# A change to a kernel

A Trainium2 kernel in raw Bass. Each change is traced through the code before it is run; then its result is given, and at the end why.

## The inputs

From the reference program:

~~~python
kernel_name = 'mk_seq_preln_d2_jaxref_r8_a4e663'
~~~

The reference program's inputs, by name, type and shape:

~~~text
L0_attn_x: float32 [4, 512, 512]
L0_attn_attn_qkvw: float32 [512, 1536]
L0_attn_attn_qkvb: float32 [1536]
L0_attn_attn_ow: float32 [512, 512]
L0_attn_attn_ob: float32 [512]
L0_ffn_q_scales: float32 [512, 16]
L0_ffn_q_vals: int32 [512, 16, 32]
L0_ffn_bias: float32 [512]
L1_attn_wq: float32 [512, 512]
L1_attn_wk: float32 [512, 512]
L1_attn_wv: float32 [512, 512]
L1_attn_wo: float32 [512, 512]
L1_ffn_k0: bool [512, 512]
L1_ffn_s0: float32 []
L1_ffn_k1: bool [512, 512]
L1_ffn_s1: float32 []
L1_ffn_k2: bool [512, 512]
L1_ffn_s2: float32 []
~~~

## The kernel

This version passes the check below. Parts that the changes do not touch are left out, as marked.

~~~python
from contextlib import ExitStack
import numpy as np
import concourse.bass as bass
from concourse import mybir
B, T, C = 4, 512, 512
HEADS = 32
HD = C // HEADS
P = 128
KT = C // P
QT = T // P
TILES = B * QT
GROUPS = B * KT
GH = P // HD
QH = 4
PARTS = 3
NEG = -1e30
SCALE = HD ** -0.5
EPS = 1e-5
EXC = round(C * 0.8)
INH = 0.8 / (1.0 - 0.8)
BLOCKS = ((0, 3), (3, 2), (5, 1))
QK_ROWS = HD * 6
MAX_ROWS = QK_ROWS + PARTS
ALU = mybir.AluOpType
ACT = mybir.ActivationFunctionType
F32 = mybir.dt.float32
F32R = mybir.dt.float32r
BF16 = mybir.dt.bfloat16
# ... lines 29 to 44 stand in the diff
    c[:, NSIN:NSIN + QT] = -np.sin(pos)
    w = np.where(np.arange(C) < EXC, 1.0, -INH).astype(np.float32).reshape(KT, P).T
    c[:, SGN_MUL:SGN_MUL + KT] = 2.0 * w
    c[:, SGN_ADD:SGN_ADD + KT] = -w
    return c
def wait(eng, sem, value):
    if not (isinstance(value, int) and value <= 0):
        eng.wait_ge(sem, value)
def gated_wait(dve, gate, sem, value):
    dve.wait_ge(sem, value)
    dve.memset(gate[:, :], 0.0)
class Memory:
    def __init__(self, nc, ctx, tag, side="left"):
        self.nc, self.ctx, self.tag, self.side, self.sems = nc, ctx, tag, side, []
    def sb(self, name, shape, dt=F32):
        return self.ctx.enter_context(self.nc.sbuf_tensor(f"{self.tag}_{name}", shape, dt, side=self.side))
    def bank(self, name):
        return self.ctx.enter_context(self.nc.psum_tensor(f"{self.tag}_{name}", [P, 512], F32))
    def sem(self, name):
        s = self.ctx.enter_context(self.nc.semaphore(f"{self.tag}_{name}"))
        self.sems.append(s)
        return s
    def clear_sems(self):
        with self.nc.Block() as block:
            @block.sync
            def _(sp):
                for s in self.sems:
                    sp.sem_clear(s)
def three_pass(pe, out, lhs_hi, lhs_lo, rhs_hi, rhs_lo, first, last):
    pe.matmul(out, lhs_hi, rhs_hi, start=first, stop=False)
    pe.matmul(out, lhs_hi, rhs_lo, start=False, stop=False)
    return pe.matmul(out, lhs_lo, rhs_hi, start=False, stop=last)
def over_batches(eng, tile):
    for qt in range(QT):
        tile(0, qt, True, True)
    with eng.Fori(1, B - 1) as b:
        for qt in range(QT):
            tile(b, qt, True, True)
    for qt in range(QT):
        tile(B - 1, qt, qt < QT - 1, qt < QT - 2)
def before(b, kt):
    return (b, kt - 1) if kt else (b - 1, QT - 1)
class QkvWeights:
    def __init__(self, nc, stack, layer, side):
        m = Memory(nc, stack, f"qkv{layer}", side)
        self.hi = m.sb("w_hi", [P, 3, KT, C], F32R)
        self.lo = m.sb("w_lo", [P, 3, KT, C], F32R)
def pre_phase(nc, layer, io, X, V, parts_dram, parts_out, const, weights):
    rope = layer == 1
    W3 = 3 * C
    w_hi, w_lo = weights.hi, weights.lo
    with ExitStack() as ctx:
        m = Memory(nc, ctx, f"pre{layer}")
        if not rope:
            w_raw = m.sb("w_raw", [P, 2, KT, C])
            bias = m.sb("bias", [P, W3])
        eps = m.sb("eps", [P, 1])
        gate = m.sb("gate", [P, 1])
        xn = m.sb("xn", [P, 2, C])
        xT_hi = m.sb("xT_hi", [P, 2, C], F32R)
        xT_lo = m.sb("xT_lo", [P, 2, C], F32R)
        stats = m.sb("stats", [P, 2, 6])
        mean_var = m.sb("mean_var", [P, 2, 2])
        std = m.sb("std", [P, 2, 1])
        rstd = m.sb("rstd", [P, 2, 1])
        qk = m.sb("qk", [P, 2, 2, C])
        turned = m.sb("turned", [P, 2, C])
        rest = m.sb("rest", [P, 2, C])
        parts = m.sb("parts", [P, 2, 2, PARTS, KT, 2 * P], BF16)
        xT_bank = m.bank("xT")
        out_bank = [m.bank(n) for n in ("q", "k", "v")]
        qkT_bank = [m.bank("qT"), m.bank("kT")]
        w_in = [m.sem(f"w_in{i}") for i in range(2)]
        bias_in, x_in = m.sem("bias_in"), m.sem("x_in")
        eps_set, w_hi_done, w_lo_done = m.sem("eps_set"), m.sem("w_hi_done"), m.sem("w_lo_done")
        ln_step, std_done, xn_done = m.sem("ln_step"), m.sem("std_done"), m.sem("xn_done")
        xT_done, xh_done, xl_done = m.sem("xT_done"), m.sem("xh_done"), m.sem("xl_done")
        mm_done = [m.sem(f"mm_{n}") for n in "qkv"]
        turn_done = [m.sem(f"turn_{n}") for n in "qk"]
        ev_done = [m.sem(f"evac_{n}") for n in "qkv"]
# ... lines 125 to 135 left out
        with nc.Block() as block:
            @block.sync
            def _(sp):
                if not rope:
# ... lines 140 to 148 left out
                    sp.dma_start(const[:, :], io["consts"]).then_inc(const_in, 16)
# ... lines 150 to 156 left out
                with sp.Fori(0, B) as b:
                    for pair in range(2):
                        for n in range(2):
                            sp.wait_ge(l_done[n], 4 * b + 2 * pair + 2)
                            for part in range(PARTS):
                                dst = parts_dram[bass.ds(4 * b, KT), n, part, :, pair * 256:pair * 256 + 256]
                                sp.dma_start(dst.rearrange("g p t -> p g t"), parts[:, pair, n, part, :, :])\
# ... lines 164 to 167 left out
            def _(act):
# ... lines 169 to 175 left out
                def turn(j, kt, n):
                    if rope:
                        act.wait_ge(mm_done[n], j + 1)
                        act.activation(turned[:, n, :], out_bank[n][:, :], ACT.Copy,
                                       scale=const[:, COS + kt:COS + kt + 1]).then_inc(turn_done[n], 1)
# ... lines 181 to 193 left out
                def tile(b, kt, xt, ln):
# ... lines 195 to 198 left out
                    if not (isinstance(j, int) and j == 0):
# ... lines 200 to 224 left out
            def _(dve):
                dve.memset(eps[:, :], EPS).then_inc(eps_set, 1)
                def ln(j, par):
# ... lines 228 to 236 left out
                    dve.tensor_scalar(xn[:, par, :], xtile(j), mean_var[:, par, 0:1], rstd[:, par, 0:1],
                                      ALU.subtract, ALU.mult).then_inc(xn_done, 1)
# ... lines 239 to 242 left out
                def evacuate(b, kt, n):
# ... lines 244 to 246 left out
                    if n == 2:
                        dve.tensor_tensor(vslice(b, kt), out_bank[2][:, :].rearrange("p (g c) -> p g c", g=KT),
                                          bias[:, 2 * C:3 * C].rearrange("p (g c) -> p g c", g=KT), ALU.add)\
                           .then_inc(ev_done[2], 1)
                    elif not rope:
                        dve.tensor_tensor(qk[:, n, par, :], out_bank[n][:, :], bias[:, n * C:(n + 1) * C], ALU.add)\
                           .then_inc(ev_done[n], 1)
                    else:
# ... lines 255 to 258 left out
                        dve.scalar_tensor_tensor(o[:, 0, :], x[:, 1, :], const[:, NSIN + kt:NSIN + kt + 1],
                                                 t[:, 0, :], ALU.mult, ALU.add)
                        dve.scalar_tensor_tensor(o[:, 1, :], x[:, 0, :], const[:, SIN + kt:SIN + kt + 1],
                                                 t[:, 1, :], ALU.mult, ALU.add).then_inc(ev_done[n], 1)
# ... lines 263 to 272 left out
                def tile(b, kt, next_x, next_ln):
# ... lines 274 to 277 left out
                    if not (isinstance(j, int) and j == 0):
# ... lines 279 to 291 left out
                            dve.tensor_tensor(w_lo[:, n, k, :], w_raw[:, n % 2, k, :], w_hi[:, n, k, :], ALU.subtract)\
                               .then_inc(w_lo_done, 1)
                        if n == 1:
                            ln(1, 1)
                else:
                    ln(1, 1)
                if not rope:
                    dve.wait_ge(const_in, 16)
                    dve.wait_ge(bias_in, 16)
                over_batches(dve, tile)
                split(B - 1, QT - 1, 1)
            @block.tensor
            def _(pe):
                ident = const[:, IDENT:IDENT + P]
                def x_transpose(j, par):
                    pe.wait_ge(xn_done, j + 1)
                    wait(pe, xl_done, j)
                    for k in range(KT):
                        t = pe.transpose(xT_bank[:, k * P:(k + 1) * P], xn[:, par, k * P:(k + 1) * P], ident)
                    t.then_inc(xT_done, 1)
                def project(j, par, n):
                    wait(pe, ev_done[n], j)
                    for k in range(KT):
                        if not rope and isinstance(j, int) and j == 0:
                            pe.wait_ge(w_lo_done, KT * n + k + 1)
                        mm = three_pass(pe, out_bank[n][:, :], xT_hi[:, par, k * P:(k + 1) * P],
                                        xT_lo[:, par, k * P:(k + 1) * P], w_hi[:, n, k, :],
                                        w_lo[:, n, k, :], k == 0, k == KT - 1)
                    mm.then_inc(mm_done[n], 1)
                def qk_transpose(j, par, n):
                    pe.wait_ge(ev_done[n], j + 1)
                    wait(pe, r_done[n], j)
                    for g in range(KT):
                        t = pe.transpose(qkT_bank[n][:, g * P:(g + 1) * P], qk[:, n, par, g * P:(g + 1) * P], ident)
                    t.then_inc(qkT_done[n], 1)
                def tile(b, kt, next_x, _):
                    j, par = 4 * b + kt, kt % 2
                    first = isinstance(j, int) and j == 0
                    pe.wait_ge(xl_done, j + 1)
                    project(j, par, 0)
                    if next_x:
                        x_transpose(j + 1, 1 - par)
                    if not first:
                        qk_transpose(j - 1, 1 - par, 1)
                    project(j, par, 1)
                    project(j, par, 2)
                    qk_transpose(j, par, 0)
                if not rope:
                    pe.wait_ge(const_in, 16)
                x_transpose(0, 0)
                over_batches(pe, tile)
                qk_transpose(TILES - 1, (TILES - 1) % 2, 1)
        m.clear_sems()
def split_by_pool(pool, hi, lo, raw, step, n):
    pool.tensor_scalar(hi, raw, 1.0, None, ALU.mult).then_inc(step, 1)
    pool.wait_ge(step, n + 1)
    pool.tensor_tensor(lo, raw, hi, ALU.subtract).then_inc(step, 1)
    pool.wait_ge(step, n + 2)
def token_tile(heads, b, qt):
    return heads[:, bass.ds(b * (QT * C), QT * C)].rearrange("p (g q c) -> p g q c", g=KT, q=QT)[:, :, qt, :]
class Post0Weights:
    def __init__(self, nc, stack):
        m = Memory(nc, stack, "post0w")
        self.hi = m.sb("w_hi", [P, 2, KT, C], F32R)
        self.lo = m.sb("w_lo", [P, 2, KT, C], F32R)
        self.bias = m.sb("bias", [P, 2, C])
        self.a_tile = m.sb("a_tile", [P, 2, C])
    def stage(self, m):
        self.raw = m.sb("w_raw", [P, 2, KT, C])
        self.codes = m.sb("codes", [P, KT, C], I32)
        self.scales = m.sb("scales", [P, KT, C])
        self.w_in = [m.sem(f"w_in{i}") for i in range(3)]
        self.step, self.bias_added = m.sem("w_step"), m.sem("bias_added")
    def load(self, sp, io):
        sp.dma_start(self.raw[:, 0, :, :], io["L0_attn_attn_ow"].rearrange("(k p) n -> p k n", p=P)).then_inc(self.w_in[0], 16)
        sp.dma_start(self.codes[:, :, :], io["L0_ffn_q_vals"].rearrange("(k p) n -> p k n", p=P)).then_inc(self.w_in[1], 16)
        for k in range(KT):
            for s in range(4):
                sp.dma_start(self.scales[32 * s:32 * s + 32, k, :],
                             io["L0_ffn_q_scales"][4 * k + s:4 * k + s + 1, :].to_broadcast([32, C]))\
# ... lines 372 to 390 stand in the diff
        pool.tensor_tensor(x, x, self.bias[:, 0, :], ALU.add)
class Post1Weights:
    def __init__(self, nc, stack):
        m = Memory(nc, stack, "post1w")
        self.hi = m.sb("w_hi", [P, KT, C], F32R)
        self.lo = m.sb("w_lo", [P, KT, C], F32R)
        self.signs = m.sb("signs", [P, 3, KT, C], F32R)
        self.s_in = m.sb("s_in", [P, 3])
        self.s2x = m.sb("s2x", [P, 3])
        self.a_tile = m.sb("a_tile", [P, 2, C])
    def stage(self, m):
        self.raw = m.sb("w_raw", [P, KT, C])
        self.bits = m.sb("bits", [P, 3, KT, C], U8)
        self.w_in = [m.sem(f"w_in{i}") for i in range(2)]
        self.step = m.sem("w_step")
    def load(self, sp, io):
        sp.dma_start(self.raw[:, :, :], io["L1_attn_wo"].rearrange("(k p) n -> p k n", p=P)).then_inc(self.w_in[0], 16)
        for n in range(3):
# ... lines 409 to 425 stand in the diff
    SPAN = 1 if causal else 2
    with ExitStack() as stack:
        m = Memory(nc, stack, f"att{layer}", "right")
        q_rows = m.sb("q_rows", [P, 4, QH, T], BF16)
        k_rows = m.sb("k_rows", [P, 4, QH, T], BF16)
        v_group = m.sb("v_group", [P, 2, QT, GH, 2 * HD])
        probs = m.sb("probs", [P, 2, QH, T])
        row_max = m.sb("row_max", [P, 2, QT, QH])
        max_rest = m.sb("max_rest", [P, QT, QH])
        zeros = m.sb("zeros", [P, QT, QH])
        max_parts = m.sb("max_parts", [P, QT, PARTS, QH], BF16)
        max_rows = m.sb("max_rows", [PARTS * QH, 2, T], BF16)
# ... lines 438 to 444 stand in the diff
        else:
            s_banks = stack.enter_context(nc.psum_tensor(f"att{layer}_s", [P, QT, 512], F32))
            s_bank = [s_banks[:, qt, :] for qt in range(QT)]
        S_ORDER = (0, 2, 1, 3) if causal else (0, 1, 2, 3)
        def with_bank(i):
            return max(i + 1, 2) if causal else i - i % SPAN + SPAN
        ST_BANKS = 3 if causal else 2
        st_bank = [m.bank(f"st{i}") for i in range(ST_BANKS)]
        o_bank = m.bank("o")
        t_bank = m.bank("t")
        t_half = t_bank[:, :].bitcast(BF16)
        consts_set, ones_set = m.sem("consts_set"), m.sem("ones_set")
        qk_in = [m.sem(f"qk_in{i}") for i in range(4)]
        s_tile, s_max = m.sem("s_tile"), m.sem("s_max")
# ... lines 459 to 465 stand in the diff
        def st_use(s, h):
            slot = 4 * (s % 2) + h
            last = max(i for i in range(slot - 8, slot) if i % 8 % ST_BANKS == slot % ST_BANKS)
            return st_bank[slot % ST_BANKS], slot - last
        def loads(t, par):
            return 8 * QK_DMAS * (t - par) + 16 * QK_DMAS
        post.stage(m)
        a_in = m.sem("a_in")
        with nc.Block() as block:
            def over_groups(eng, group, head, tail):
                for t in range(head):
                    group(t, t % 2)
                pairs = (GROUPS - head - tail) // 2
                with eng.Fori(0, pairs) as i:
                    group(2 * i + head, head % 2)
                    group(2 * i + head + 1, (head + 1) % 2)
                for t in range(head + 2 * pairs, GROUPS):
                    group(t, t % 2)
            @block.sync
            def _(sp):
                def load(t, par, quad):
                    buf = 2 * par + quad
                    for k_part, (at, count) in enumerate(BLOCKS):
                        for rows, n in ((q_rows, 0), (k_rows, 1)):
                            for i in range(count):
                                src = parts_dram[bass.ds(t, 1), n, k_part if n else i, quad * 64:quad * 64 + 64, :]
                                sp.dma_start(rows[(at + i) * HD:(at + i + 1) * HD, buf, :, :],
                                             src.rearrange("o (h d) t -> d (o h) t", d=HD)).then_inc(qk_in[buf], 16)
                def place_max(v, par, quad):
                    sp.wait_ge(max_copied, v + 1)
                    for part in range(PARTS):
                        sp.dma_start(q_rows[QK_ROWS + part:QK_ROWS + part + 1, 2 * par + quad, :, :],
                                     max_rows[part * QH:(part + 1) * QH, quad, :]).then_inc(max_in[quad], 16)
                def group(t, par):
                    static = isinstance(t, int)
                    place_max(2 * t + 1, par, 1)
                    if not static or t + 2 < GROUPS:
                        sp.wait_ge(st_tile, 16 * (2 * t + 1))
                        load(t + 2, par, 0)
                    if not static or t + 1 < GROUPS:
                        place_max(2 * t + 2, 1 - par, 0)
                    if not static or t + 2 < GROUPS:
                        sp.wait_ge(st_tile, 16 * (2 * t + 2))
                        load(t + 2, par, 1)
                for t in range(2):
                    for quad in range(2):
                        load(t, t, quad)
                for pair in range(2):
                    sp.wait_ge(parts_out[pair], B * 96)
                place_max(0, 0, 0)
                post.load(sp, io)
                over_groups(sp, group, 1, 3)
                sp.wait_ge(ctx_done, 2 * KT)
                for qt in range(2):
                    sp.dma_start(post.a_tile[:, qt, :].rearrange("p (g c) -> p g c", g=KT),
                                 token_tile(heads, 0, qt)).then_inc(a_in, 16)
                sp.wait_ge(a_in, 32)
            @block.gpsimd
            def _(pool):
                for par in range(2):
                    pool.memset(v_group[:, par, :, :, :], 1.0).then_inc(ones_set, 1)
                for buf in range(4):
                    pool.wait_ge(ones_set, 2 + buf)
                    pool.memset(k_rows[QK_ROWS:MAX_ROWS, buf, :, :], -1.0).then_inc(ones_set, 1)
                pool.wait_ge(ones_set, 6)
                pool.memset(zeros[:, :, :], 0.0).then_inc(ones_set, 1)
                pool.wait_ge(ones_set, 7)
                def max_split(v, quad):
                    pool.wait_ge(s_max, 16 * (v + 1))
                    wait(pool, maxT_done, v)
                    pool.tensor_tensor(max_parts[:, :, 0, :], row_max[:, quad, :, :], zeros[:, :, :], ALU.add)\
                        .then_inc(part_step, 1)
                    pool.wait_ge(part_step, 3 * v + 1)
                    pool.tensor_tensor(max_rest[:, :, :], row_max[:, quad, :, :], max_parts[:, :, 0, :], ALU.subtract)\
                        .then_inc(part_step, 1)
                    pool.wait_ge(part_step, 3 * v + 2)
                    pool.tensor_tensor(max_parts[:, :, 1, :], max_rest[:, :, :], zeros[:, :, :], ALU.add)\
                        .then_inc(part_step, 1)
                    pool.wait_ge(part_step, 3 * v + 3)
                    pool.tensor_tensor(max_parts[:, :, 2, :], max_rest[:, :, :], max_parts[:, :, 1, :], ALU.subtract)\
                        .then_inc(parts_ready, 1)
                def group(t, par):
                    wait(pool, pv_done, STEPS * (t - 1))
                    src = heads[:, bass.ds(t * C, C)].rearrange("p (k h d) -> p k h d", k=QT, h=GH)
# ... lines 550 to 570 stand in the diff
                        dve.wait_ge(s_tile, 16 * v + 4 * h + with_bank(i))
                        src = s_bank[qt] if causal else s_banks[:, qt:qt + SPAN, :]
                        dve.reduce_max(row_max[:, quad, qt:qt + SPAN, h:h + 1], src, AX_X)\
                           .then_inc(s_max, SPAN)
                def normalize(v, t, quad):
                    dve.wait_ge(oT_done, v + 1)
                    o = t_bank[:, :].rearrange("p (q h d) -> p q h d", q=QT, h=QH)
                    dve.reciprocal(sums[:, :, :], o[:, :, :, HD]).then_inc(sums_done, 1)
                    dve.wait_ge(sums_done, v + 1)
                    dst = heads[:, bass.ds(t * C, C)].rearrange("p (q c) -> p q c", q=QT)
                    dst = dst[:, :, quad * 64:quad * 64 + 64].rearrange("p q (h d) -> p q h d", h=QH)
                    inv = sums[:, :, :].unsqueeze(3).to_broadcast([P, QT, QH, HD])
                    dve.tensor_tensor(dst, o[:, :, :, 0:HD], inv, ALU.mult).then_inc(ctx_done, 1)
                def group(t, par):
                    static = isinstance(t, int)
                    for s in range(STEPS):
                        if not static or t + 1 < GROUPS:
                            head_max(2 * t + 2 + s // QH, s // QH, s % QH)
                        if s == 2 and not (static and t == 0):
                            normalize(2 * t - 1, t - 1, 1)
                        if s == 6:
                            normalize(2 * t, t, 0)
                for s in range(STEPS):
                    head_max(s // QH, s // QH, s % QH)
                over_groups(dve, group, 1, 1)
                normalize(2 * GROUPS - 1, GROUPS - 1, 1)
            @block.scalar
            def _(act):
                def copy_max(v, quad):
                    act.wait_ge(maxT_done, v + 1)
                    act.activation(max_rows[:, quad, :], t_half[0:PARTS * QH, 0:T], ACT.Copy).then_inc(max_copied, 1)
                def copy_out(v, step):
                    act.wait_ge(pv_done, step + 1)
                    act.activation(o_rows[:, :], o_bank[:, :], ACT.Copy).then_inc(o_copied, 1)
                def group(t, par):
                    first = isinstance(t, int) and t == 0
                    last = isinstance(t, int) and t + 1 == GROUPS
                    for s in range(STEPS):
                        k = s % QT
                        q0 = k * P if causal else 0
                        for h in range(QH):
                            act.wait_ge(st_tile, 4 * STEPS * t + 4 * s + h + 1)
                            act.activation(probs[:, s % 2, h, q0:T], st_use(s, h)[0][:, q0:T], ACT.Exp, scale=SCALE)\
                               .then_inc(exp_done, 1)
                            if s == 1 and h == 0 and not first:
                                copy_out(2 * t - 1, STEPS * t - 1)
                            if s == 2 and h == 0:
                                copy_max(2 * t + 1, 1)
                            if s == 5 and h == 0:
                                copy_out(2 * t, STEPS * t + 3)
                            if s == 6 and h == 0 and not last:
                                copy_max(2 * t + 2, 0)
                copy_max(0, 0)
                over_groups(act, group, 1, 1)
                copy_out(2 * GROUPS - 1, STEPS * GROUPS - 1)
            @block.tensor
            def _(pe):
                pe.wait_ge(consts_set, 2)
                def score_tile(v, buf, h, i):
                    qt = S_ORDER[i]
                    n = (qt + 1) * P if causal else T
                    wait(pe, s_max, 16 * v + 4 * h - QT + with_bank(i))
# ... lines 633 to 639 stand in the diff
                    q0 = k * P if causal else 0
# ... lines 641 to 649 stand in the diff
                    q0 = k * P if causal else 0
                    step = STEPS * t + s
# ... lines 652 to 658 stand in the diff
                    mm.then_inc(pv_done, 1)
                def max_transpose(v):
                    pe.wait_ge(parts_ready, v + 1)
                    wait(pe, max_copied, v)
                    wait(pe, ctx_done, v - 2)
                    for qt in range(QT):
                        t = pe.transpose(t_half[0:PARTS * QH, qt * P:(qt + 1) * P],
                                         max_parts[:, qt, :, :], identb[:, :])
                    t.then_inc(maxT_done, 1)
                def out_transpose(v, maxima):
                    pe.wait_ge(o_copied, v + 1)
                    pe.wait_ge(max_copied, maxima)
                    wait(pe, ctx_done, v)
                    for qt in range(QT):
                        t = pe.transpose(t_bank[:, qt * P:(qt + 1) * P], o_rows[:, qt * P:(qt + 1) * P],
                                         const[:, IDENT:IDENT + P])
                    t.then_inc(oT_done, 1)
                def group(t, par):
                    first = isinstance(t, int) and t == 0
                    last = isinstance(t, int) and t + 1 == GROUPS
                    for s in range(STEPS):
                        quad = s // QT
                        if s % QT == 0:
                            if not last:
                                pe.wait_ge(qk_in[2 * (1 - par) + quad], loads(t + 1, 1 - par))
                            pe.wait_ge(max_in[quad], 16 * PARTS * (t + 1))
                        for h in range(ST_BANKS):
                            shifted_tile(t, s, 2 * par + quad, h)
                        if not last:
                            for i in range(QT):
                                score_tile(2 * t + 2 + quad, 2 * (1 - par) + quad, s % QT, i)
                        for h in range(ST_BANKS, QH):
                            shifted_tile(t, s, 2 * par + quad, h)
                        if s > 0:
                            weigh(t, par, s - 1)
                        elif not first:
                            weigh(t - 1, 1 - par, STEPS - 1)
                        if s == 1:
                            max_transpose(2 * t + 1)
                        if s == 2 and not first:
                            out_transpose(2 * t - 1, 2 * t + 2)
                        if s == 5 and not last:
                            max_transpose(2 * t + 2)
                        if s == 6:
                            out_transpose(2 * t, 2 * t + 2 if last else 2 * t + 3)
                for quad in range(2):
                    pe.wait_ge(qk_in[quad], loads(0, 0))
                    for h in range(QH):
                        for i in range(QT):
                            score_tile(quad, quad, h, i)
                pe.wait_ge(ones_set, 6)
                max_transpose(0)
                over_groups(pe, group, 1, 1)
                weigh(GROUPS - 1, 1, STEPS - 1)
                out_transpose(2 * GROUPS - 1, 2 * GROUPS)
        m.clear_sems()
def fetch_outputs(sp, heads, a_tile, b, qt, a_in, aT_done):
    j = QT * b + qt
    wait(sp, aT_done, j - 1)
    sp.dma_start(a_tile[:, qt % 2, :].rearrange("p (g c) -> p g c", g=KT), token_tile(heads, b, qt))\
      .then_inc(a_in[qt % 2], 16)
def outputs_in(b, qt):
    return 16 * (b * (QT // 2) + qt // 2)
def low_part(dve, out, bank, high):
    return dve.tensor_tensor(out, bank, high, ALU.subtract)
def post0_phase(nc, io, X, heads, const, weights, qkv):
    w_hi, w_lo, bias, a_tile = weights.hi, weights.lo, weights.bias, weights.a_tile
    with ExitStack() as stack:
        m = Memory(nc, stack, "post0")
        eps = m.sb("eps", [P, 1])
        gate = m.sb("gate", [P, 1])
        aT_hi = m.sb("aT_hi", [P, 2, C], F32R)
        aT_lo = m.sb("aT_lo", [P, 2, C], F32R)
        xT_hi = m.sb("xT_hi", [P, 2, C], F32R)
        xT_lo = m.sb("xT_lo", [P, 2, C], F32R)
        xn = m.sb("xn", [P, 2, C])
        stats = m.sb("stats", [P, 6])
        mean_var = m.sb("mean_var", [P, 2])
        std = m.sb("std", [P, 1])
        rstd = m.sb("rstd", [P, 1])
        next_raw = m.sb("next_raw", [P, 2, KT, C])
        aT_bank, xT_bank = m.bank("aT"), m.bank("xT")
        o_bank = [m.bank(f"o{i}") for i in range(2)]
        f_bank = [m.bank(f"f{i}") for i in range(2)]
# ... lines 743 to 751 left out
        with nc.Block() as block:
            @block.sync
            def _(sp):
# ... lines 755 to 758 left out
                def tile(b, qt, one, two):
                    if two:
                        fetch_outputs(sp, heads, a_tile, b + (qt + 2) // QT, (qt + 2) % QT, a_in, aT_done)
                    if isinstance(b, int) and b == B - 1 and qt == 0:
# ... lines 763 to 767 left out
            def _(pool):
                def next_high(n):
                    pool.wait_ge(next_in, 16 * (n + 1))
                    pool.tensor_scalar(qkv.hi[:, n, :, :], next_raw[:, n % 2, :, :], 1.0, None, ALU.mult)\
                        .then_inc(next_split, 1)
                def next_low(n):
                    pool.wait_ge(next_split, 2 * n + 1)
                    pool.tensor_tensor(qkv.lo[:, n, :, :], next_raw[:, n % 2, :, :], qkv.hi[:, n, :, :], ALU.subtract)\
                        .then_inc(next_split, 1)
                def tile(b, qt, one, two):
                    j = QT * b + qt
                    pool.wait_ge(xn_done, j + 1)
                    pool.tensor_tensor(xtile(j), xtile(j), bias[:, 1, :], ALU.add).then_inc(bias_added, 1)
                    if isinstance(b, int) and b == 0:
# ... lines 782 to 787 left out
                    if isinstance(b, int) and b == B - 1:
# ... lines 789 to 796 left out
            def _(act):
                def high(out, bank, ready, j, done):
                    act.wait_ge(ready, j + 1)
                    act.activation(out, bank, ACT.Copy).then_inc(done, 1)
# ... lines 801 to 818 left out
            def _(dve):
# ... lines 820 to 823 left out
                def attended(j, par):
                    dve.wait_ge(o_done, j + 1)
                    dve.tensor_tensor(xtile(j), o_bank[par][:, :], xtile(j), ALU.add).then_inc(o_read, 1)
# ... lines 827 to 830 left out
                def normalized(j, par):
# ... lines 832 to 835 left out
                    dve.tensor_scalar(xn[:, par, :], xtile(j), mean_var[:, 0:1], rstd[:, 0:1],
                                      ALU.subtract, ALU.mult).then_inc(xn_done, 1)
                def final(j, par):
                    dve.wait_ge(bias_added, j + 1)
                    dve.wait_ge(f_done, j + 1)
                    dve.tensor_tensor(xtile(j), f_bank[par][:, :], xtile(j), ALU.add).then_inc(x_final, 1)
                def tile(b, qt, one, two):
# ... lines 843 to 851 left out
                    if not (isinstance(j, int) and j == 0):
# ... lines 853 to 860 left out
            def _(pe):
                ident = const[:, IDENT:IDENT + P]
# ... lines 863 to 874 left out
                def product(bank, hi, lo, w, done):
                    for k in range(KT):
                        mm = three_pass(pe, bank[:, :], hi[:, k * P:(k + 1) * P], lo[:, k * P:(k + 1) * P],
                                        w_hi[:, w, k, :], w_lo[:, w, k, :], k == 0, k == KT - 1)
                    mm.then_inc(done, 1)
# ... lines 880 to 887 left out
                def tile(b, qt, one, two):
# ... lines 889 to 894 left out
                    if not (isinstance(j, int) and j == 0):
# ... lines 896 to 902 left out
def post1_phase(nc, X, heads, const, out, weights):
    a_tile, signs, s_in, s2x = weights.a_tile, weights.signs, weights.s_in, weights.s2x
    with ExitStack() as stack:
# ... lines 906 to 910 left out
        act_hi = m.sb("act_hi", [P, 3, KT, T], F32R)
        act_lo = m.sb("act_lo", [P, 3, KT, T], F32R)
        relu = m.sb("relu", [P, KT, T])
# ... lines 914 to 918 left out
        aT_bank = m.bank("aT")
        xT_bank = [m.bank(f"xT{i}") for i in range(2)]
        o_bank = [m.bank(f"o{i}") for i in range(2)]
        h_bank = [m.bank(f"h{i}") for i in range(2)]
# ... lines 923 to 933 left out
        with nc.Block() as block:
# ... lines 935 to 1008 left out
            def _(dve):
# ... lines 1010 to 1013 left out
                def attended(j, par):
                    dve.wait_ge(o_done, j + 1)
                    dve.tensor_tensor(xtile(j), o_bank[par % 2][:, :], xtile(j), ALU.add).then_inc(o_read, 1)
# ... lines 1017 to 1020 left out
                def normalized(j, par):
# ... lines 1022 to 1024 left out
                    dve.tensor_scalar(xn[:, par, :], xtile(j), mean_var[:, 0:1], rstd[:, 0:1],
                                      ALU.subtract, ALU.mult).then_inc(xn_done, 1)
# ... lines 1027 to 1031 left out
                def batch(b, more):
# ... lines 1033 to 1058 left out
                    for qt in range(QT):
                        dve.wait_ge(h_done, BANKS * b + 2 * KT + qt + 1)
                        dve.scalar_tensor_tensor(xtile(QT * b + qt), h_bank[qt % 2][:, :], s_in[:, 2:3],
                                                 xtile(QT * b + qt), ALU.mult, ALU.add).then_inc(x_final, 1)
# ... lines 1063 to 1071 left out
            def _(pe):
                ident = const[:, IDENT:IDENT + P]
# ... lines 1074 to 1079 left out
                def attended(j, par):
                    pe.wait_ge(al_done, j + 1)
                    wait(pe, o_read, j - 1)
                    for k in range(KT):
                        mm = three_pass(pe, o_bank[par][:, :], aT_hi[:, par, k * P:(k + 1) * P],
                                        aT_lo[:, par, k * P:(k + 1) * P], weights.hi[:, k, :], weights.lo[:, k, :],
                                        k == 0, k == KT - 1)
                    mm.then_inc(o_done, 1)
                def bank_free(b, use):
                    if use < 2:
                        wait(pe, x_final, QT * b - 1 + use)
                    elif use < 2 * KT + 2:
# ... lines 1092 to 1094 left out
                def layer(b, n, outputs):
                    for o in outputs:
                        bank_free(b, KT * n + o)
                        for k in range(KT):
                            if n:
                                pe.wait_ge(hl_done, 2 * KT * b + KT * (n - 1) + k + 1)
                            w = signs[:, n, k, o * P:(o + 1) * P]
                            pe.matmul(h_bank[o % 2][:, :], w, act_hi[:, n, k, :], start=(k == 0), stop=False)
                            mm = pe.matmul(h_bank[o % 2][:, :], w, act_lo[:, n, k, :], start=False, stop=(k == KT - 1))
                        mm.then_inc(h_done, 1)
                def last_layer(b):
                    for qt in range(QT):
                        bank_free(b, 2 * KT + qt)
                        for k in range(KT):
                            pe.wait_ge(hl_done, 2 * KT * b + KT + k + 1)
                            w = signs[:, 2, k, :]
                            pe.matmul(h_bank[qt % 2][:, :], act_hi[:, 2, k, qt * P:(qt + 1) * P], w,
                                      start=(k == 0), stop=False)
                            mm = pe.matmul(h_bank[qt % 2][:, :], act_lo[:, 2, k, qt * P:(qt + 1) * P], w,
                                           start=False, stop=(k == KT - 1))
                        mm.then_inc(h_done, 1)
# ... lines 1116 to 1150 left out
def build(nc, io, out, phases=6):
    parts_dram = [nc.dram_tensor(f"qk_parts{i}", [GROUPS, 2, PARTS, P, T], BF16, kind="Internal").ap() for i in range(2)]
    with ExitStack() as ctx:
        m = Memory(nc, ctx, "main")
        X = m.sb("x", [P, TILES * C])
        const = m.sb("const", [P, CONSTS])
        parts_out = [[m.sem(f"parts_out{i}{n}") for n in range(2)] for i in range(2)]
        heads = m.sb("heads", [P, TILES * C])
        with ExitStack() as stack:
            pre_phase(nc, 0, io, X, heads, parts_dram[0], parts_out[0], const, QkvWeights(nc, stack, 0, "right"))
        with ExitStack() as qkv_stack:
            with ExitStack() as stack:
                post = Post0Weights(nc, stack)
                if phases > 1:
                    attention_phase(nc, 0, io, X, heads, parts_dram[0], parts_out[0], const, post)
                qkv = QkvWeights(nc, qkv_stack, 1, "right")
                if phases > 2:
                    post0_phase(nc, io, X, heads, const, post, qkv)
            if phases > 3:
                pre_phase(nc, 1, io, X, heads, parts_dram[1], parts_out[1], const, qkv)
        with ExitStack() as stack:
            post = Post1Weights(nc, stack)
            if phases > 4:
                attention_phase(nc, 1, io, X, heads, parts_dram[1], parts_out[1], const, post)
            if phases > 5:
                post1_phase(nc, X, heads, const, out, post)
TURNED = ("L0_ffn_q_scales", "L0_ffn_q_vals", "L1_attn_wq", "L1_attn_wk", "L1_attn_wv")
ROWS = ("L0_attn_attn_qkvb", "L0_attn_attn_ob", "L0_ffn_bias", "L1_ffn_s0", "L1_ffn_s1", "L1_ffn_s2")
def lay_out(inputs):
    arrays = {}
    for name, a in inputs.items():
        a = np.asarray(a)
        if name in TURNED:
            a = a.reshape(C, -1).T
        elif name == "L1_attn_wo":
            a = a.T
        elif name in ROWS:
            a = a.reshape(1, -1)
        arrays[name] = np.ascontiguousarray(a)
    arrays["consts"] = table_of_constants()
    return arrays
def kernel(**inputs):
# ... lines 1193 to 1198 left out
    out = nc.dram_tensor("out", (B, T, C), F32, kind="ExternalOutput").ap()
# ... lines 1200 to 1202 left out
~~~

## The check

Each version is built for the chip and then run in the instruction-level simulator with its race detector on. The run must end, and the outputs must be finite and agree with the reference within bounds. A version can fail by a data race, a semaphore race, a deadlock, NaN or inf, wrong values, a read of memory that it has not written, or a refusal by the build. The simulator fills memory that was never written with NaN and refuses most reads of bytes that still belong to an earlier tile.

## Change 1, to the kernel above

~~~diff
--- before.py
+++ after.py
@@ -29,16 +29,15 @@
 I32 = mybir.dt.int32
 U8 = mybir.dt.uint8
 AX_X = mybir.AxisListType.X
-IDENT, MASK_S, MASK_ST = 0, P, 2 * P
-COS, SIN, NSIN = 3 * P, 3 * P + QT, 3 * P + 2 * QT
-SGN_MUL, SGN_ADD = 3 * P + 3 * QT, 3 * P + 3 * QT + KT
-CONSTS = 3 * P + 3 * QT + 2 * KT
+IDENT, MASK = 0, P
+COS, SIN, NSIN = 2 * P, 2 * P + QT, 2 * P + 2 * QT
+SGN_MUL, SGN_ADD = 2 * P + 3 * QT, 2 * P + 3 * QT + KT
+CONSTS = 2 * P + 3 * QT + 2 * KT
 def table_of_constants():
     c = np.zeros((P, CONSTS), np.float32)
     r = np.arange(P)
     c[:, IDENT:IDENT + P] = np.eye(P)
-    c[:, MASK_S:MASK_S + P] = np.where(r[None, :] > r[:, None], NEG, 0.0)
-    c[:, MASK_ST:MASK_ST + P] = np.where(r[:, None] > r[None, :], NEG, 0.0)
+    c[:, MASK:MASK + P] = np.where(r[None, :] > r[:, None], NEG, 0.0)
     pos = np.arange(T, dtype=np.float32).reshape(QT, P).T
     c[:, COS:COS + QT] = np.cos(pos)
     c[:, SIN:SIN + QT] = np.sin(pos)
@@ -372,19 +371,19 @@
                   .then_inc(self.w_in[1], 16)
         for n, name in enumerate(("L0_attn_attn_ob", "L0_ffn_bias")):
             sp.dma_start(self.bias[:, n, :], io[name].to_broadcast([P, C])).then_inc(self.w_in[2], 16)
-    def prepare(self, pool, part, const):
-        if part == 0:
+    def prepare(self, pool, t, s, const):
+        if (t, s) == (0, 0):
             pool.wait_ge(self.w_in[0], 16)
             split_by_pool(pool, self.hi[:, 0, :, :], self.lo[:, 0, :, :], self.raw[:, 0, :, :], self.step, 0)
             pool.wait_ge(self.w_in[2], 32)
-        elif part == 1:
+        if (t, s) == (1, 0):
             pool.wait_ge(self.w_in[1], 16 * 17)
             pool.tensor_scalar(self.raw[:, 1, :, :], self.codes[:, :, :], -128.0, None, ALU.add).then_inc(self.step, 1)
             pool.wait_ge(self.step, 3)
             pool.tensor_tensor(self.raw[:, 1, :, :], self.raw[:, 1, :, :], self.scales[:, :, :], ALU.mult)\
                 .then_inc(self.step, 1)
             pool.wait_ge(self.step, 4)
-        else:
+        if (t, s) == (2, 0):
             split_by_pool(pool, self.hi[:, 1, :, :], self.lo[:, 1, :, :], self.raw[:, 1, :, :], self.step, 4)
     def add_bias(self, pool, t, X):
         x = X[:, bass.ds(t * C, C)]
@@ -409,17 +408,19 @@
             sp.dma_start(self.bits[:, n, :, :], io[f"L1_ffn_k{n}"].rearrange("(k p) n -> p k n", p=P))\
               .then_inc(self.w_in[1], 16)
             sp.dma_start(self.s_in[:, n:n + 1], io[f"L1_ffn_s{n}"].to_broadcast([P, 1])).then_inc(self.w_in[1], 16)
-    def prepare(self, pool, part, const):
-        if part == 0:
+    def prepare(self, pool, t, s, const):
+        if t == 0 and s >= KT:
+            k = s - KT
             pool.wait_ge(self.w_in[0], 16)
-            split_by_pool(pool, self.hi[:, :, :], self.lo[:, :, :], self.raw[:, :, :], self.step, 0)
+            split_by_pool(pool, self.hi[:, k, :], self.lo[:, k, :], self.raw[:, k, :], self.step, 2 * k)
+        if t == 1 and s == 0:
             pool.wait_ge(self.w_in[1], 96)
             pool.tensor_scalar(self.s2x[:, :], self.s_in[:, :], 2.0, None, ALU.mult)
-        for n in ((), (0,), (1, 2))[part]:
-            for k in range(KT):
-                mul = const[:, SGN_MUL + k:SGN_MUL + k + 1] if n else 2.0
-                add = const[:, SGN_ADD + k:SGN_ADD + k + 1] if n else -1.0
-                pool.tensor_scalar(self.signs[:, n, k, :], self.bits[:, n, k, :], mul, add, ALU.mult, ALU.add)
+        if t == 1 or (t == 2 and s < KT):
+            n, k = 2 * (t - 1) + s // KT, s % KT
+            mul = const[:, SGN_MUL + k:SGN_MUL + k + 1] if n else 2.0
+            add = const[:, SGN_ADD + k:SGN_ADD + k + 1] if n else -1.0
+            pool.tensor_scalar(self.signs[:, n, k, :], self.bits[:, n, k, :], mul, add, ALU.mult, ALU.add)
 def attention_phase(nc, layer, io, X, heads, parts_dram, parts_out, const, post):
     causal = layer == 1
     STEPS = 2 * QT
@@ -438,7 +439,7 @@
         sums = m.sb("sums", [P, QT, QH])
         o_rows = m.sb("o_rows", [P, T])
         identb = m.sb("identb", [P, P], BF16)
-        maskb = m.sb("maskb", [P, 2, P], BF16)
+        maskb = m.sb("maskb", [P, P], BF16)
         if causal:
             s_wide, s_narrow, s_both = m.bank("s_3"), m.bank("s_1"), m.bank("s_0_2")
             s_bank = [s_both[:, 3 * P:], s_narrow[:, 0:2 * P], s_both[:, 0:3 * P], s_wide[:, :]]
@@ -459,7 +460,7 @@
         part_step, parts_ready, maxT_done = m.sem("part_step"), m.sem("parts_ready"), m.sem("maxT_done")
         max_copied = m.sem("max_copied")
         max_in = [m.sem(f"max_in{i}") for i in range(2)]
-        st_tile, exp_done, pv_done = m.sem("st_tile"), m.sem("exp_done"), m.sem("pv_done")
+        st_tile, exp_done, masked, pv_done = m.sem("st_tile"), m.sem("exp_done"), m.sem("masked"), m.sem("pv_done")
         v_ready, o_copied, oT_done = m.sem("v_ready"), m.sem("o_copied"), m.sem("oT_done")
         sums_done, ctx_done = m.sem("sums_done"), m.sem("ctx_done")
         QK_DMAS = 12
@@ -550,21 +551,26 @@
                     for k in range(QT):
                         copy = pool.tensor_copy(v_group[:, par, k, :, 0:HD], src[:, k, :, :])
                     copy.then_inc(v_ready, 1)
-                    if isinstance(t, int) and t < 3:
-                        post.prepare(pool, t, const)
+                    for s in range(STEPS):
+                        if causal:
+                            pool.wait_ge(exp_done, 4 * STEPS * t + 4 * s + 4)
+                            q0 = s % QT * P
+                            diagonal = probs[:, s % 2, :, q0:q0 + P]
+                            pool.affine_select(diagonal, diagonal, [[0, QH], [1, P]], ALU.is_ge, 0.0, base=0,
+                                               channel_multiplier=-1).then_inc(masked, 1)
+                        if isinstance(t, int) and t < 3:
+                            post.prepare(pool, t, s, const)
+                        if s % QH == QH - 1 and (not isinstance(t, int) or t + 1 < GROUPS):
+                            max_split(2 * t + 2 + s // QH, s // QH)
                     if not causal:
                         post.add_bias(pool, t, X)
-                    if not isinstance(t, int) or t + 1 < GROUPS:
-                        max_split(2 * t + 2, 0)
-                        max_split(2 * t + 3, 1)
                 max_split(0, 0)
                 max_split(1, 1)
                 over_groups(pool, group, 3, 1)
             @block.vector
             def _(dve):
                 dve.tensor_copy(identb[:, :], const[:, IDENT:IDENT + P]).then_inc(consts_set, 1)
-                dve.tensor_copy(maskb[:, :, :], const[:, MASK_S:MASK_S + 2 * P].rearrange("p (a c) -> p a c", a=2))\
-                   .then_inc(consts_set, 1)
+                dve.tensor_copy(maskb[:, :], const[:, MASK:MASK + P]).then_inc(consts_set, 1)
                 def head_max(v, quad, h):
                     for i in range(0, QT, SPAN):
                         qt = S_ORDER[i]
@@ -633,7 +639,7 @@
                     mm = pe.matmul(s_bank[qt], q_rows[0:QK_ROWS, buf, h, qt * P:(qt + 1) * P],
                                    k_rows[0:QK_ROWS, buf, h, 0:n], start=True, stop=not causal)
                     if causal:
-                        mm = pe.matmul(s_bank[qt][:, n - P:n], identb[:, :], maskb[:, 0, :], start=False, stop=True)
+                        mm = pe.matmul(s_bank[qt][:, n - P:n], identb[:, :], maskb[:, :], start=False, stop=True)
                     mm.then_inc(s_tile, 1)
                 def shifted_tile(t, s, buf, h):
                     k = s % QT
@@ -641,9 +647,7 @@
                     bank, back = st_use(s, h)
                     wait(pe, exp_done, 4 * STEPS * t + 4 * s + h - back + 1)
                     mm = pe.matmul(bank[:, q0:T], k_rows[0:MAX_ROWS, buf, h, k * P:(k + 1) * P],
-                                   q_rows[0:MAX_ROWS, buf, h, q0:T], start=True, stop=not causal)
-                    if causal:
-                        mm = pe.matmul(bank[:, q0:q0 + P], identb[:, :], maskb[:, 1, :], start=False, stop=True)
+                                   q_rows[0:MAX_ROWS, buf, h, q0:T], start=True, stop=True)
                     mm.then_inc(st_tile, 1)
                 def weigh(t, par, s):
                     k = s % QT
@@ -652,7 +656,10 @@
                     if k == 0:
                         wait(pe, o_copied, 2 * t + s // QT)
                         pe.wait_ge(v_ready, t + 1)
-                    pe.wait_ge(exp_done, 4 * step + 4)
+                    if causal:
+                        pe.wait_ge(masked, step + 1)
+                    else:
+                        pe.wait_ge(exp_done, 4 * step + 4)
                     for h in range(QH):
                         mm = pe.matmul(o_bank[32 * h:32 * h + 32, q0:T], v_group[:, par, k, s // QT * QH + h, :],
                                        probs[:, s % 2, h, q0:T], start=(k == 0), stop=(k == QT - 1))
~~~

### Trace

1. The hunks in order.
 - Constants: `MASK_S, MASK_ST` become one `MASK`; the later columns and `CONSTS` shift down by P.
 - `Post0Weights.prepare`: signature `(pool, t, s, const)`, with the three parts at (0,0), (1,0), (2,0).
 - `Post1Weights.prepare`: the weight split is per k, and the sign tiles are one per step. It touches `hi`, `lo`, `signs`, `s2x`, `step`.
 - `maskb` shrinks to `[P, P]`.
 - New semaphore `masked`.
 - Pool `group`: a step loop with `affine_select` on `probs`, `prepare`, and `max_split` at s = 3 and 7; `add_bias` stays inside the group.
 - DVE copies one mask. `score_tile` uses `maskb[:, :]`.
 - `shifted_tile` loses its mask matmul.
 - `weigh` waits on `masked` when causal.

2. Constants. P=128, QT=KT=4: IDENT 0..127, MASK 128..255, COS 256, SIN 260, NSIN 264, SGN_MUL 268, SGN_ADD 272, CONSTS 276. The two sign blocks end at 276, so nothing overlaps or spills. `const` is `[P, CONSTS]` and `arrays["consts"]` comes from the same table. The kept mask is NEG where column > row, which is what `maskb[:, 0, :]` held. The DVE still makes two `consts_set` increments, matching `pe.wait_ge(consts_set, 2)`.

3. Which way does the new select cut? In `shifted_tile` the stationary operand is keys k*P.. and the moving operand is queries q0.., so partition p is a key and the column is a query. The affine value is -p + c under `is_ge`: kept where query >= key, else 0.0. The old MASK_ST put NEG where row > column, hence exp 0 in the same places. The pattern `[[0, QH], [1, P]]` matches the shape [128, 4, 128] of `probs[:, s % 2, :, q0:q0 + P]`. For s=7, q0 is 384 and the slice ends at 512. Columns beyond q0+P have every query above every key and need no mask. Each diagonal block k is handled once per quad.

4. Is the operand legal? `probs` is fp32 in SBUF, and GpSimd only lacks PSUM access. The write is in place and element for element. The Trainium skill's GPSIMD page warns that a Pool instruction may read stale bytes that a different core wrote in the previous one; here each core serves its own 16 partitions, and no neighbouring Pool instruction touches `probs`.

5. Could exp overflow before the select? The row max covers only allowed keys, so a masked score may exceed it. exp takes 0.25 × the difference, so inf needs a gap above about 352. q and k are projections of normalised rows with 16 entries per head. The printed lines do not give the weights' size, so this is a small residual risk. A finite large value is replaced, not multiplied, so it leaves no trace in the sum.

6. Who orders ACT writes, the Pool select and PE reads? ACT increments `exp_done` once per head; Pool waits `4 * STEPS * t + 4 * s + 4`. At t=0, s=0 that is 4, at t=7, s=3 it is 240, at t=15, s=7 it is 512: all four heads of that step. Pool increments `masked` once per step; PE waits `step + 1`: 1, 60, 128. Pool runs all 16 groups (3 static, 6 pairs from `2 * i + 3`, then t=15), so 128 is reached. The off-diagonal ACT writes reach PE through the same chain.

7. May exp of step s+2 overwrite the slot while Pool or PE uses it? ACT waits only on `st_tile`. PE issues `weigh(s)` in its step s+1, before any `shifted_tile` of step s+2, and the Trainium skill's TensorE page says matmuls complete in program order. So `st_tile` of s+2 implies weigh(s), which implies `masked` of s. At the edge, weigh(t-1, 7) is issued at step 0 of group t, before the tiles of (t, 1), which share slot 1. The order holds.

8. PSUM in `shifted_tile`: one matmul per tile, `start=True, stop=True`, over `q0:T`; exp reads exactly `q0:T`. The guard on `exp_done` with `back` is unchanged, and `st_tile` still rises once per tile.

9. Does Pool, now tied to exp, deadlock? Start: max_split(0) and (1) precede the groups. max_split(1) needs `maxT_done` 1, from `max_transpose(0)` in the PE prologue, with s_max 32 from the DVE prologue. Group 0 steps 0 to 3 need only exps. max_split(2) after mask 3 needs s_max 48 (DVE s=3, fed by PE step 3) and `maxT_done` 2 (PE step 1, fed by max_split(1)). PE needs its parts at step 5. Before that PE needs masked 4 at step 4, already issued by Pool, and masked 5 at step 5, issued after max_split(2), whose inputs are ready by step 3. No cycle.

10. max_split(3) at s=7 needs s_max 64, so DVE must pass `normalize(0)` at s=6. That needs `out_transpose(0)` in PE step 6, hence `o_copied` 1 (ACT s=5, pv_done 4, weigh(3) in PE step 4) and `max_copied` 3 (ACT s=6 after `maxT_done` 3 from PE step 5). PE weigh(6) at step 7 needs masked 7, issued before max_split(3). PE group 1 step 0 needs masked 8, issued before max_split(3) as well. PE group 1 step 1 needs v_ready 2 and parts_ready 4, both after max_split(3), whose inputs come from group 0. A middle group repeats this; t=15 skips max_split on Pool and `max_transpose(2t+2)` on PE.

11. `v_group`: Pool group t waits `pv_done` 8(t-1), which is weigh(t-2, 7), issued at PE group t-1 step 0; Pool has already masked through (t-1, 7). Closed. Heads: `normalize` of t follows weigh of t, which waited on `v_ready`, so V is copied before it is overwritten. `row_max` quad 0 is rewritten from scores of group t issued after `max_transpose(2t)`, which waited on `parts_ready`; quad 1 likewise.

12. `prepare`, layer 0: `step` values 2, 3, 4, 6 as before, waits in the same order. Layer 1: k=0..3 at s=4..7 of t=0 with n = 0, 2, 4, 6; waits 1,2 / 3,4 / 5,6 / 7,8 match two increments each. `w_in[1]` 96 = 3 × 32 at (1,0), before the first read of `bits` in the same step. Signs: t=1 gives n=0 for s<4 and n=1 for s>=4; t=2, s<4 gives n=2. All twelve tiles are written with their old multipliers. SP issues these loads after `place_max(0, 0, 0)`, which needs only max_split(0), so the waits are met.

13. `add_bias` after the splits touches only X slice t, which no printed attention line uses otherwise. In layer 0 `masked` is never waited on and `weigh` keeps `exp_done`. `m.sem` registers `masked` for `clear_sems`.

14. Weighing up: the riskiest new access is the in-place select on `probs` between exp and `weigh`; it is closed by `pool.wait_ge(exp_done, ...)`, `pe.wait_ge(masked, step + 1)` and PE program order towards `st_tile`. The remaining doubts are exp overflow and the builder's view of the select. The forecast is a pass.

Verdict before the run: it passes the check (chance of passing: 88 in 100).

### Result

The version passed the check.

## Why change 1 passed

A near version read memory that it had not written, or went out of bounds:

~~~text
RuntimeError: Attempt to read data for sbuf tensor post0w_bias (id: 28) accessed memory that's potentially conflicting with
  - pre0_xT_lo (line 59, 
~~~

From that version to this one:

~~~diff
--- before.py
+++ after.py
@@ -552,6 +552,4 @@
                         copy = pool.tensor_copy(v_group[:, par, k, :, 0:HD], src[:, k, :, :])
                     copy.then_inc(v_ready, 1)
-                    if not causal:
-                        post.add_bias(pool, t, X)
                     for s in range(STEPS):
                         if causal:
@@ -565,4 +563,6 @@
                         if s % QH == QH - 1 and (not isinstance(t, int) or t + 1 < GROUPS):
                             max_split(2 * t + 2 + s // QH, s // QH)
+                    if not causal:
+                        post.add_bias(pool, t, X)
                 max_split(0, 0)
                 max_split(1, 1)
~~~

The place that could most easily have broken is layer 0's first bias add. `add_bias` runs `pool.tensor_tensor(x, x, self.bias[:, 0, :], ALU.add)`, and `bias` is filled by the two `self.w_in[2]` DMAs. The printed Pool code waits for them in one place: `pool.wait_ge(self.w_in[2], 32)`, inside `prepare` under `if (t, s) == (0, 0):`.

The change moves `post.prepare(pool, t, s, const)` into the step loop. The wait therefore covers the add only if the add comes after step 0 of group 0. It does: `if not causal: post.add_bias(pool, t, X)` stands below the loop. Pool then issues 32-count wait, later steps, add; 2 × 16 = 32 means both bias rows have landed. Later groups inherit the wait. The old code was protected the same way, because `post.prepare(pool, t, const)` preceded the add.

The near version differs only in putting `add_bias` above the loop. Its first add preceded the wait. The message names a read of `post0w_bias` on bytes potentially conflicting with `pre0_xT_lo`, a tensor of the earlier phase. The message does not name the instruction, but the place of this add is all that differs, and the add reads `self.bias`.

The rule comes from the stated check and the message: for most reads, bytes must be written under their present owner before being read. The need for the full completion count before DMA data is used comes from the Trainium skill's DMA page.

The trace in hindsight. The outcome was right, but its reasons miss the risk that the near version shows. Steps 6, 7, 9 and 10 close the select's ordering and the deadlock question; their counts hold.

Step 13, `touches only X slice t`: false. The add also reads `self.bias[:, 0, :]`, whose DMA wait now sits in `prepare` at (0, 0).

Step 4, `no neighbouring Pool instruction touches probs`: false. From t=3 on, selects of successive steps are mostly neighbours; they use alternate slots `s % 2`.

Step 5, `above about 352`, is a rounded figure and not a fault: fp32 exp overflows near 88.7, and 88.7 / 0.25 is about 355.

Step 12, `needs only max_split(0)`: `place_max` waits on `max_copied`, so it also needs `max_transpose(0)` and `copy_max(0, 0)`.

The pass settles overflow for these inputs and the build's acceptance of the select, in the simulator; the chip is not run.

To carry over. When a helper that holds a DMA wait is moved into a loop, list every later reader on that engine which relied on the wait, and check that each still comes after the iteration that executes it.
